# Grouped convolution with conditioning, gated FFN and residual

A Trainium2 kernel in raw Bass, and a series of changes to it. Each change is traced through the code, then its result is given.

For each of `G` channel groups the kernel transposes blocks of `x` on the tensor engine, convolves them with two Toeplitz matrices `ta` and `tb`, adds the conditioning context and stages the windows by DMA. Each group then passes through two FFN blocks, in which gate, up and down products run in three high/low passes and the residual is added before the store. Group 0's convolution and first FFN block are unrolled together with the loading, permuting, transposing and splitting of the weights; `Fori` loops then overlap one group's FFN with the next group's convolution, and the last group's second FFN block follows them. The sync, GPSIMD, tensor, scalar and vector queues are ordered only by explicit semaphores. The tensors of the closed `early` and `late` stacks share SBUF bytes with tensors allocated after them, so semaphores must also order those reuses.

## The inputs

The reference program's inputs, by name, type and shape:

~~~text
x: float32 [128, 32, 512]
cond_128: float32 [128, 128]
fside_S_0: float32 [32]
L0_cond_weight: float32 [32, 8, 9]
L0_cond_c_weight: float32 [32, 128]
L0_ffn_W_gate: float32 [1376, 512]
L0_ffn_W_up: float32 [1376, 512]
L0_ffn_W_down: float32 [512, 1376]
~~~

## The kernel

This version passes the check below.

~~~python
from contextlib import ExitStack
import concourse.bass as bass
from concourse import mybir
F32 = mybir.dt.float32
F32R = mybir.dt.float32r
BF16 = mybir.dt.bfloat16
ALU = mybir.AluOpType
ACT = mybir.ActivationFunctionType
P = 128
def adaln_ffn(nc, x, cond, bias, conv_w, ctx_w, w_gate, w_up, w_down, out):
    N, CH, L = x.shape
    _, CG, TAPS = conv_w.shape
    F = w_gate.shape[0]
    G = CH // CG
    PAD = TAPS // 2
    R = P // CG
    KC = L // P
    JJ = P // R
    WB = 4
    STEPS = L // R // WB
    TOK = WB * P
    OB = TOK // N
    FC = -(-F // P)
    HEAD_P = R - PAD
    HEAD0 = HEAD_P * CG
    HALO = TAPS - 1
    QN = HALO + R
    TB0 = (R - HALO) * CG
    ROW = L + PAD
    assert N == P and CG == 8 and R == 16 and KC == 4 and QN % 2 == 0 and CH * CG * TAPS == conv_w.shape[0] * conv_w.shape[1] * conv_w.shape[2]
    def width(fc):
        return min(P, F - fc * P)
    GATE, UP, DOWN = range(3)
    EC = 6
    E = 2 * EC
    PER_STEP = (1, 1, 1, 1, 1, 1, 1, 1)
    NPERM = 3
    PERM_AHEAD = 2
    NLATE = 4
    NDOWN = 2
    assert EC >= 3
    def late_before_up(f):
        return ([(DOWN, 0)] if f == 0 else []) + ([(GATE, f + 2)] if EC <= f + 2 < FC else [])
    def late_after_up(f):
        return ([(UP, f + 2)] if EC <= f + 2 < FC else []) + ([(DOWN, f + 1)] if f + 1 < FC else [])
    units = [(kind, fc) for fc in range(EC) for kind in (GATE, UP)]
    for f in range(FC):
        units += late_before_up(f) + late_after_up(f)
    UNITS = len(units)
    number = {unit: n for n, unit in enumerate(units)}
    def gu(v):
        return (v % 2, v // 2)
    def permuter(v):
        return "POOL" if v >= E and v % 2 == 1 else "ACT"
    def permuted(v):
        return sum(permuter(w) == permuter(v) for w in range(v + 1))
    def early_at(k):
        first = sum(PER_STEP[:k])
        return range(min(first, E), min(first + PER_STEP[k], E) if k < STEPS else E)
    with ExitStack() as ctx:
        def sb(name, shape, dt=F32, stack=ctx):
            return stack.enter_context(nc.sbuf_tensor(name, shape, dt))
        def ps(name, shape):
            return ctx.enter_context(nc.psum_tensor(name, shape, F32))
        def sem(name):
            return ctx.enter_context(nc.semaphore(name))
        wgu_hi = sb("wgu_hi", [P, KC, 2, F], F32R)
        wgu_lo = sb("wgu_lo", [P, KC, 2, F], F32R)
        with ExitStack() as early:
            w_early = sb("w_early", [P, E, ROW], F32, early)
            perm_early = sb("perm_early", [P, NPERM, L], F32, early)
            x_first = sb("x_first", [P, KC - 1, CG, P], F32, early)
        wd_hi = sb("wd_hi", [P, FC, L], F32R)
        wd_lo = sb("wd_lo", [P, FC, L], F32R)
        h_hi = sb("h_hi", [P, KC, TOK], F32R)
        h_lo = sb("h_lo", [P, KC, TOK], F32R)
        g_hi = sb("g_hi", [P, 2, TOK], F32R)
        g_lo = sb("g_lo", [P, 2, TOK], F32R)
        stage = sb("stage", [P, 2, KC, TOK])
        with ExitStack() as late:
            w_late = sb("w_late", [P, NLATE, ROW], F32, late)
            perm_late = sb("perm_late", [P, NPERM, L], F32, late)
            down_nat = sb("down_nat", [P, NDOWN, KC, P], F32, late)
        xt_hi = sb("xt_hi", [P, (2 * WB + 1) * P], F32R)
        xt_lo = sb("xt_lo", [P, (2 * WB + 1) * P], F32R)
        x_in = sb("x_in", [P, CG, P])
        x_blk = sb("x_blk", [P, WB, R, CG])
        win = sb("win", [P, JJ, P])
        head = sb("head", [P, P])
        act_f = sb("act_f", [P, TOK])
        res = sb("res", [P, OB, L])
        ctxb = sb("ctxb", [P, G, P])
        toep = sb("toep", [P, G, QN, CG])
        ta_hi = sb("ta_hi", [P, P], F32R)
        ta_lo = sb("ta_lo", [P, P], F32R)
        tb_hi = sb("tb_hi", [P, P], F32R)
        tb_lo = sb("tb_lo", [P, P], F32R)
        ident = sb("ident", [P, P])
        ctx_w_rep = res[:, 0, :].rearrange("d (g p o) -> d g p o", g=G, p=R)
        cond_nat = res[:, 1, 0:P]
        cond_t = res[:, 1, P:2 * P]
        ctx_w_nat = res[0:CH, 1, 256:384]
        conv_w_t = res[0:CG * TAPS, 1, 384:384 + 3 * CH // 2].bitcast(BF16).rearrange("k (a o) -> k a o", a=3)
        conv_w_nat = res[0:CH, 1, 432:432 + CG * TAPS]
        conv_w_rest = res[0:CG * TAPS, 2, 160:160 + 2 * CH].rearrange("k (a o) -> k a o", a=2)
        SEL_W = QN + R - 1
        select = res[0:CG * TAPS, 2, 0:CG * SEL_W // 2].bitcast(BF16).rearrange("k (s c) -> k s c", c=CG)
        bias_nat = res[0:1, 2, 320:320 + CH]
        ones = res[0:1, 2, 352:352 + P]
        bias_rep = res[0:1, 3, :].rearrange("d (g p o) -> d g p o", g=G, p=R)
        acc = ps("acc", [P, OB, L])
        gate_ps = ps("gate_ps", [P, TOK])
        up_ps = ps("up_ps", [P, TOK])
        xt_ps = ps("xt_ps", [P, WB * P])
        conv_ps = ps("conv_ps", [P, WB * P])
        small_in = sem("small_in")
        consts = sem("consts")
        setup_t = sem("setup_t")
        parts = sem("parts")
        setup_c = sem("setup_c")
        setup_mm = sem("setup_mm")
        setup_done = sem("setup_done")
        w_loaded = [sem(f"w_loaded{i}") for i in range(E)]
        late_loaded = [sem(f"late_loaded{i}") for i in range(NLATE)]
        down_loaded = [sem(f"down_loaded{i}") for i in range(NDOWN)]
        w_wrapped = sem("w_wrapped")
        w_permuted = {e: sem(f"w_permuted_{e}") for e in ("ACT", "POOL")}
        w_turned = sem("w_turned")
        w_hi_done = sem("w_hi_done")
        w_lo_done = sem("w_lo_done")
        acc_free = sem("acc_free")
        x_first_loaded = [sem(f"x_first_loaded{i}") for i in range(KC)]
        x_loaded = sem("x_loaded")
        blocking = sem("blocking")
        x_blocked = sem("x_blocked")
        x_turned = sem("x_turned")
        xt_hi_done = sem("xt_hi_done")
        xt_lo_done = sem("xt_lo_done")
        t_hi_done = sem("t_hi_done")
        t_lo_done = sem("t_lo_done")
        conv_done = sem("conv_done")
        conv_out = sem("conv_out")
        staged = [[sem(f"staged{half}_{i}") for i in range(KC)] for half in range(2)]
        h_hi_done = sem("h_hi_done")
        h_lo_done = sem("h_lo_done")
        h_read = sem("h_read")
        gate_done = sem("gate_done")
        sig_done = sem("sig_done")
        silu_done = sem("silu_done")
        up_done = sem("up_done")
        g_done = sem("g_done")
        g_hi_done = sem("g_hi_done")
        g_lo_done = sem("g_lo_done")
        g_read = sem("g_read")
        y_done = sem("y_done")
        res_loaded = [sem(f"res_loaded{i}") for i in range(OB)]
        y_stored = [sem(f"y_stored{i}") for i in range(OB)]
        def weight_views(u, wgu, wd):
            kind, fc = units[u]
            w = width(fc)
            if u < E:
                bank = acc[:, u % OB, :]
            else:
                bank = (xt_ps, conv_ps)[(u - E) % 2][:]
            if kind == DOWN:
                return wd[0:w, fc, :], bank[0:w, :]
            return wgu[:, :, kind, fc * P:fc * P + w], bank.rearrange("p (i f) -> p i f", f=P)[:, :, 0:w]
        CPG = STEPS + 1
        LD = 16
        def split3(hi_w, lo_w, hi_x, lo_x):
            return ((hi_w, hi_x), (lo_w, hi_x), (hi_w, lo_x))
        def x_place(grp, i):
            return x_first[:, i - 1] if isinstance(grp, int) and i > 0 else x_in[:]
        def load_x(eng, grp, i):
            eng.dma_start(x_place(grp, i), x[:, bass.ds(grp * CG, CG), i * P:(i + 1) * P]
                          ).then_inc(x_first_loaded[i] if isinstance(grp, int) else x_loaded, LD)
        def blocks(grp, k):
            if isinstance(grp, int) and k % 2 == 1:
                return act_f[:].rearrange("n (b r c) -> n b r c", b=WB, r=R)
            return x_blk
        def copy_block(copy, grp, k):
            r0 = (k % 2) * WB * R
            copy(blocks(grp, k)[:, :, :, :], x_place(grp, k // 2)[:, :, r0:r0 + WB * R]
                 .rearrange("n c (b r) -> n b r c", r=R)).then_inc(x_blocked, 1)
        def w_nat(v):
            return w_early[:, v, :] if v < E else w_late[:, (v - E) % NLATE, :]
        def w_perm(v):
            return perm_early[:, v % NPERM, :] if v < E else perm_late[:, (v - E) % NPERM, :]
        def permute_w(eng, copy, v):
            w = width(v // 2)
            eng.wait_ge(w_wrapped, v + 1)
            if v >= E + NPERM or NPERM <= v < E:
                eng.wait_ge(w_turned, number[gu(v - NPERM)] + 1)
            elif v >= E:
                eng.wait_ge(conv_done, CPG)
            copy(w_perm(v)[0:w].rearrange("f (i p j) -> f i p j", i=KC, p=R),
                 w_nat(v)[0:w, PAD:ROW].rearrange("f (i j p) -> f i p j", i=KC, p=R)
                 ).then_inc(w_permuted[permuter(v)], 1)
        def load_w(eng, v):
            kind, fc = gu(v)
            w = width(fc)
            if v >= E + NLATE:
                eng.wait_ge(w_turned, number[gu(v - NLATE)] + 1)
            elif v == E:
                eng.wait_ge(conv_done, CPG)
            done = w_loaded[v] if v < E else late_loaded[(v - E) % NLATE]
            eng.dma_start(w_nat(v)[0:w, 0:L], (w_gate, w_up)[kind][fc * P:fc * P + w, :]).then_inc(done, LD)
        def windows(grp, i):
            if isinstance(grp, int) and i in (1, 2):
                return res[:, 2 * i - 2:2 * i, :].rearrange("p a (w n) -> p (a w) n", n=P)
            return win
        block = ctx.enter_context(nc.Block())
        @block.sync
        def _(sp):
            def stage_chunk(grp, i):
                sp.wait_ge(conv_out, CPG * grp + 2 * i + 3)
                for o in range(CG):
                    sp.dma_start(stage[:, o // OB, i, (o % OB) * P:(o % OB + 1) * P],
                                 windows(grp, i)[o:P:CG, :, :]).then_inc(staged[o // OB][i], LD)
            def load_res(blk):
                for tt in range(OB):
                    sp.dma_start(res[:, tt, :], x[:, bass.ds(blk * OB + tt, 1), :]).then_inc(res_loaded[tt], LD)
            def store_y(blk, last=False):
                for tt in range(OB):
                    sp.wait_ge(acc_free, OB * blk + tt + 1)
                    sp.dma_start(out[:, bass.ds(blk * OB + tt, 1), :], res[:, tt, :]).then_inc(y_stored[tt], LD)
                for tt in range(OB):
                    sp.wait_ge(y_stored[tt], LD * (blk + 1))
                if not last:
                    load_res(blk + 1)
            def load_down(fc):
                w = width(fc)
                if fc >= NDOWN:
                    sp.wait_ge(w_turned, number[DOWN, fc - NDOWN] + 1)
                sp.dma_start(down_nat[:, fc % NDOWN, :, 0:w], w_down[:, fc * P:fc * P + w].rearrange("(q d) f -> d q f", d=P)
                             ).then_inc(down_loaded[fc % NDOWN], LD)
            sp.dma_start(conv_w_nat, conv_w.rearrange("o c k -> o (c k)")).then_inc(small_in, LD)
            sp.dma_start(ctx_w_nat, ctx_w).then_inc(small_in, LD)
            sp.dma_start(cond_nat, cond).then_inc(small_in, LD)
            sp.dma_start(bias_nat, bias.rearrange("(a o) -> a o", a=1)).then_inc(small_in, LD)
            load_x(sp, 0, 0)
            for i in range(1, KC):
                load_w(sp, 2 * i - 2)
                load_w(sp, 2 * i - 1)
                load_x(sp, 0, i)
            for v in range(2 * KC - 2, E):
                load_w(sp, v)
            for i in range(KC):
                stage_chunk(0, i)
            for v in range(E, E + NLATE):
                load_w(sp, v)
            for half in range(2):
                sp.wait_ge(staged[half][KC - 1], LD * OB)
            for fc in range(NDOWN):
                load_down(fc)
            for i in (1, 2):
                for half in range(2):
                    sp.wait_ge(staged[half][i], LD * OB)
            load_res(0)
            for kind, fc in units[E:]:
                if kind == DOWN and fc >= NDOWN:
                    load_down(fc)
                elif kind != DOWN and 2 * fc + kind >= E + NLATE:
                    load_w(sp, 2 * fc + kind)
            sp.wait_ge(w_turned, UNITS)
            def iteration(g, conv):
                if conv:
                    sp.wait_ge(x_blocked, STEPS * (g + 1))
                    load_x(sp, g + 1, 0)
                store_y(2 * g)
                if conv:
                    for i in range(KC):
                        if i < KC - 1:
                            sp.wait_ge(x_blocked, STEPS * (g + 1) + 2 * i + 2)
                            load_x(sp, g + 1, i + 1)
                        if i == 0:
                            sp.wait_ge(h_lo_done, 2 * KC * (g + 1))
                        stage_chunk(g + 1, i)
                store_y(2 * g + 1, last=not conv)
            with sp.Fori(0, G - 1) as g:
                iteration(g, True)
            iteration(G - 1, False)
        @block.gpsimd
        def _(pool):
            pool.memset(ident[:], 0.0).then_inc(consts, 1)
            pool.memset(res[0:CG * TAPS, 2, 0:CG * SEL_W // 2], 0.0).then_inc(consts, 1)
            pool.memset(ones, 1.0).then_inc(consts, 1)
            pool.memset(tb_hi[:, 0:TB0].bitcast(F32), 0.0).then_inc(consts, 1)
            pool.memset(tb_lo[:, 0:TB0].bitcast(F32), 0.0).then_inc(consts, 1)
            pool.wait_ge(consts, 5)
            pool.affine_select(out=ident[:], in_=ident[:], compare_op=ALU.not_equal, fill=1.0, base=0,
                               pattern=[[-1, P]], channel_multiplier=1).then_inc(consts, 1)
            sel = select[:, R - 1:R - 1 + TAPS, :]
            pool.affine_select(out=sel, in_=sel, compare_op=ALU.not_equal, fill=1.0, base=0,
                               pattern=[[-1, TAPS], [-TAPS, CG]], channel_multiplier=1).then_inc(consts, 1)
            def block_x(grp, k):
                if isinstance(grp, int):
                    pool.wait_ge(x_first_loaded[k // 2], LD)
                elif k % 2 == 0:
                    pool.wait_ge(x_loaded, LD * (KC * (grp - 1) + k // 2 + 1))
                if not isinstance(grp, int):
                    pool.wait_ge(x_turned, STEPS * grp + k)
                elif k == 1:
                    pool.wait_ge(x_blocked, 1)
                else:
                    pool.wait_ge(x_turned, k - 1)
                pool.sem_inc(blocking, 1)
                copy_block(pool.tensor_copy, grp, k)
            def wrap_w(v):
                if v < E:
                    pool.wait_ge(w_loaded[v], LD)
                else:
                    pool.wait_ge(late_loaded[(v - E) % NLATE], LD * ((v - E) // NLATE + 1))
                w = width(v // 2)
                pool.tensor_copy(w_nat(v)[0:w, L:ROW], w_nat(v)[0:w, 0:PAD]).then_inc(w_wrapped, 1)
            for v in range(PERM_AHEAD):
                wrap_w(v)
            for k in range(STEPS + 1):
                if k < STEPS - 1:
                    block_x(0, k + 1)
                for u in early_at(k):
                    if u + PERM_AHEAD < E:
                        wrap_w(u + PERM_AHEAD)
            for v in range(E, 2 * FC):
                wrap_w(v)
                if permuter(v) == "POOL":
                    permute_w(pool, pool.tensor_copy, v)
            with pool.Fori(0, G - 1) as g:
                for k in range(STEPS):
                    block_x(g + 1, k)
        @block.tensor
        def _(pe):
            def setup_transposes():
                pe.wait_ge(consts, 7)
                pe.wait_ge(small_in, 4 * LD)
                pe.transpose(xt_ps[0:CG * TAPS, 0:CH], conv_w_nat, ident[0:CH, 0:CH])
                pe.transpose(xt_ps[:, P:P + CH], ctx_w_nat, ident[0:CH, 0:CH])
                pe.transpose(xt_ps[:, 2 * P:3 * P], cond_nat, ident[:]).then_inc(setup_t, 1)
            def setup_products():
                pe.wait_ge(setup_c, 1)
                for q in range(QN):
                    bank, at = (gate_ps, up_ps)[q // (QN // 2)], (q % (QN // 2)) * CH
                    first = QN - 1 - q
                    for n in range(3):
                        mm = pe.matmul(bank[:, at:at + CH], select[:, first:first + R, :], conv_w_t[:, n, :],
                                       start=n == 0, stop=n == 2)
                mm.then_inc(setup_mm, 1)
                for g in range(G):
                    pe.matmul(conv_ps[:, g * P:(g + 1) * P], ctx_w_rep[:, g, :, :], cond_t, start=True, stop=False)
                    mm = pe.matmul(conv_ps[:, g * P:(g + 1) * P], bias_rep[:, g, :, :], ones, start=False, stop=True)
                mm.then_inc(setup_mm, 1)
            def turn_x(grp, k):
                pe.wait_ge(x_blocked, STEPS * grp + k + 1)
                if isinstance(grp, int) and k == 0:
                    pe.wait_ge(setup_c, 1)
                else:
                    pe.wait_ge(xt_lo_done, STEPS * grp + k)
                for b in range(WB):
                    mm = pe.transpose(xt_ps[:, b * P:(b + 1) * P], blocks(grp, k)[:, b, :, :], ident[:])
                mm.then_inc(x_turned, 1)
            def conv_head(grp):
                pe.wait_ge(t_lo_done, grp + 1)
                pe.wait_ge(xt_lo_done, STEPS * grp + 1)
                if isinstance(grp, int):
                    pe.wait_ge(setup_done, 2)
                else:
                    pe.wait_ge(conv_out, CPG * grp)
                passes = split3(tb_hi, tb_lo, xt_hi, xt_lo)
                for n, (t, v) in enumerate(passes):
                    mm = pe.matmul(conv_ps[:, 0:P], t[:], v[:, 0:P], start=n == 0, stop=n == 2)
                mm.then_inc(conv_done, 1)
            def conv_step(grp, k):
                pe.wait_ge(conv_out, CPG * grp + k + 1)
                at = (k % 2) * WB * P
                for n, (t, v) in enumerate(split3(ta_hi, ta_lo, xt_hi, xt_lo)):
                    pe.matmul(conv_ps[:], t[:], v[:, at:at + WB * P], start=n == 0, stop=False)
                cols = (WB if k < STEPS - 1 else WB - 1) * P
                for n, (t, v) in enumerate(split3(tb_hi, tb_lo, xt_hi, xt_lo)):
                    if n == 0:
                        pe.wait_ge(xt_hi_done, STEPS * grp + min(k + 2, STEPS))
                    elif n == 2:
                        pe.wait_ge(xt_lo_done, STEPS * grp + min(k + 2, STEPS))
                    mm = pe.matmul(conv_ps[:, 0:cols], t[:], v[:, at + P:at + P + cols], start=False, stop=n == 2)
                mm.then_inc(conv_done, 1)
            def turn_w(u):
                kind, fc = units[u]
                w = width(fc)
                _, bank = weight_views(u, wgu_hi, wd_hi)
                if u >= E + 2:
                    pe.wait_ge(w_lo_done, u - 1)
                elif u == E:
                    pe.wait_ge(xt_lo_done, STEPS)
                elif u == E + 1:
                    pe.wait_ge(conv_out, CPG)
                elif u >= OB:
                    pe.wait_ge(w_lo_done, u - OB + 1)
                if kind == DOWN:
                    pe.wait_ge(down_loaded[fc % NDOWN], LD * (fc // NDOWN + 1))
                    for dq in range(KC):
                        mm = pe.transpose(bank[:, dq * P:(dq + 1) * P], down_nat[:, fc % NDOWN, dq, 0:w], ident[:])
                else:
                    v = 2 * fc + kind
                    pe.wait_ge(w_permuted[permuter(v)], permuted(v))
                    for i in range(KC):
                        mm = pe.transpose(bank[:, i, :], w_perm(v)[0:w, i * P:(i + 1) * P], ident[0:w, 0:w])
                mm.then_inc(w_turned, 1)
            def product(bank, which, f, chunks=range(KC), fresh_at=None, last_read=False, new_w=False):
                w = width(f)
                if new_w:
                    pe.wait_ge(w_lo_done, number[which, f] + 1)
                for i in chunks:
                    if fresh_at is not None:
                        pe.wait_ge(h_lo_done, fresh_at + i + 1)
                    for n, (wt, hv) in enumerate(split3(wgu_hi, wgu_lo, h_hi, h_lo)):
                        mm = pe.matmul(bank[0:w, :], wt[:, i, which, f * P:f * P + w], hv[:, i, :],
                                       start=i == 0 and n == 0, stop=i == KC - 1 and n == 2)
                    if last_read and i < KC - 1:
                        mm.then_inc(h_read, 1)
                return mm
            def down(t, blk, half, f, new_w=False):
                pe.wait_ge(g_lo_done, t + 1)
                if new_w:
                    pe.wait_ge(w_lo_done, number[DOWN, f] + 1)
                w = width(f)
                for tt in range(OB):
                    if f == 0 and not new_w:
                        pe.wait_ge(acc_free, OB * blk - OB + tt + 1)
                    at = slice(tt * P, (tt + 1) * P)
                    for n, (gs, wt) in enumerate(((g_hi, wd_hi), (g_hi, wd_lo), (g_lo, wd_hi))):
                        mm = pe.matmul(acc[:, tt, :], gs[0:w, (half * FC + f) % 2, at], wt[0:w, f, :], start=f == 0 and n == 0, stop=f == FC - 1 and n == 2)
                    if f == FC - 1 and tt < OB - 1:
                        mm.then_inc(y_done, 1)
                mm.then_inc(g_read, 1)
            setup_transposes()
            turn_x(0, 0)
            setup_products()
            for k in range(STEPS):
                if k < STEPS - 1:
                    turn_x(0, k + 1)
                for u in early_at(k):
                    turn_w(u)
                if k == 0:
                    conv_head(0)
                conv_step(0, k)
            for u in early_at(STEPS):
                turn_w(u)
            product(gate_ps, GATE, 0, range(KC - 1), fresh_at=0, new_w=True)
            product(up_ps, UP, 0, range(KC - 1), new_w=True)
            product(gate_ps, GATE, 0, [KC - 1], fresh_at=0).then_inc(gate_done, 1)
            product(up_ps, UP, 0, [KC - 1]).then_inc(up_done, 1)
            def ffn_block(g, half, conv, new_w=False):
                blk = 2 * g + half
                for f in range(FC):
                    t = blk * FC + f
                    nf = (f + 1) % FC
                    more = conv or half == 0 or f < FC - 1
                    if more:
                        pe.wait_ge(silu_done, t + 1)
                        product(gate_ps, GATE, nf, fresh_at=KC * (blk + 1) if nf == 0 else None,
                                new_w=new_w and nf > 0).then_inc(gate_done, 1)
                    if new_w:
                        for unit in late_before_up(f):
                            turn_w(number[unit])
                    if conv and half == 1 and f == 0:
                        pe.wait_ge(w_lo_done, UNITS)
                    if conv and half == 1 and f < STEPS:
                        turn_x(g + 1, f)
                    if more:
                        pe.wait_ge(g_done, t + 1)
                        product(up_ps, UP, nf, last_read=nf == FC - 1, new_w=new_w and nf > 0).then_inc(up_done, 1)
                    if new_w:
                        for unit in late_after_up(f):
                            turn_w(number[unit])
                    if conv and half == 1 and f == 0:
                        conv_head(g + 1)
                    if conv and half == 1 and 1 <= f <= STEPS:
                        conv_step(g + 1, f - 1)
                    down(t, blk, half, f, new_w=new_w)
            ffn_block(0, 0, True, new_w=True)
            with pe.Fori(0, G - 1) as g:
                ffn_block(g, 1, True)
                ffn_block(g + 1, 0, True)
            ffn_block(G - 1, 1, False)
        @block.scalar
        def _(act):
            def hi(dst, src):
                return act.activation(dst, src, ACT.Copy)
            def split_toep(grp):
                if isinstance(grp, int):
                    act.wait_ge(setup_done, 1)
                else:
                    act.wait_ge(conv_done, CPG * grp)
                hi(ta_hi[:], toep[:, bass.ds(grp, 1), HALO:QN, :])
                hi(tb_hi[:, TB0:P], toep[:, bass.ds(grp, 1), 0:HALO, :]).then_inc(t_hi_done, 1)
            def split_x(grp, k):
                if k >= 2:
                    act.wait_ge(conv_done, CPG * grp + k)
                elif not isinstance(grp, int):
                    act.wait_ge(conv_done, CPG * grp)
                act.wait_ge(x_turned, STEPS * grp + k + 1)
                at = (k % 2) * WB * P
                last = hi(xt_hi[:, at:at + WB * P], xt_ps[:])
                if k % 2 == 0 and k > 0:
                    last = hi(xt_hi[:, 2 * WB * P:], xt_ps[:, 0:P])
                last.then_inc(xt_hi_done, 1)
            def split_w(u):
                act.wait_ge(w_turned, u + 1)
                dst, src = weight_views(u, wgu_hi, wd_hi)
                hi(dst, src).then_inc(w_hi_done, 1)
            def split_h(grp, half, first=False):
                blk = 2 * grp + half
                for i in range(KC):
                    act.wait_ge(staged[half][i], LD * OB * (grp + 1))
                    if first:
                        pass
                    elif i < KC - 1:
                        act.wait_ge(h_read, (KC - 1) * (blk - 1) + i + 1)
                    else:
                        act.wait_ge(up_done, FC * blk)
                    hi(h_hi[:, i, :], stage[:, half, i, :]).then_inc(h_hi_done, 1)
            def sigmoid(s, f, first=False):
                act.wait_ge(gate_done, s + 1)
                if not first:
                    act.wait_ge(g_lo_done, s)
                w = width(f)
                act.activation(act_f[0:w, :], gate_ps[0:w, :], ACT.Sigmoid).then_inc(sig_done, 1)
            def split_g(s, f, slot, unused=False):
                act.wait_ge(g_done, s + 1)
                if not unused:
                    act.wait_ge(g_read, s - 1)
                w = width(f)
                hi(g_hi[0:w, slot, :], act_f[0:w, :]).then_inc(g_hi_done, 1)
            def weights(u):
                if u + PERM_AHEAD < E:
                    permute_w(act, hi, u + PERM_AHEAD)
                split_w(u)
            act.wait_ge(consts, 7)
            act.activation(head[0:1, 0:1], ones[0:1, 0:1], ACT.Sigmoid)
            act.wait_ge(x_first_loaded[0], LD)
            copy_block(hi, 0, 0)
            split_x(0, 0)
            for v in range(PERM_AHEAD):
                permute_w(act, hi, v)
            split_toep(0)
            for k in range(STEPS):
                if k < STEPS - 1:
                    split_x(0, k + 1)
                for u in early_at(k):
                    weights(u)
            for u in early_at(STEPS):
                weights(u)
            split_h(0, 0, first=True)
            sigmoid(0, 0, first=True)
            split_g(0, 0, 0, unused=True)
            def ffn_block(g, half, conv, new_w=False):
                for f in range(FC):
                    s, nf = (2 * g + half) * FC + f + 1, (f + 1) % FC
                    if conv or half == 0 or f < FC - 1:
                        sigmoid(s, nf)
                        if new_w:
                            for unit in late_before_up(f):
                                split_w(number[unit])
                        if conv and half == 1 and f == 0:
                            split_toep(g + 1)
                        if conv and half == 1 and f < STEPS:
                            split_x(g + 1, f)
                        if nf == FC - 1 and half == 0:
                            split_h(g, 1)
                        if nf == FC - 1 and half == 1 and conv:
                            split_h(g + 1, 0)
                        split_g(s, nf, (half * FC + f + 1) % 2, unused=new_w and f == 0)
                        if new_w:
                            for unit in late_after_up(f):
                                split_w(number[unit])
                            if EC <= f + 3 < FC:
                                permute_w(act, hi, 2 * (f + 3))
            ffn_block(0, 0, True, new_w=True)
            with act.Fori(0, G - 1) as g:
                ffn_block(g, 1, True)
                ffn_block(g + 1, 0, True)
            ffn_block(G - 1, 1, False)
        @block.vector
        def _(dve):
            def lo(dst, src, hi_part):
                return dve.tensor_tensor(dst, src, hi_part.bitcast(F32), ALU.subtract)
            def turn_small():
                dve.wait_ge(setup_t, 1)
                for n in range(3):
                    rest = xt_ps[0:CG * TAPS, 0:CH] if n == 0 else conv_w_rest[:, n - 1, :]
                    dve.tensor_copy(conv_w_t[:, n, :], rest).then_inc(parts, 1)
                    if n < 2:
                        dve.wait_ge(parts, 2 * n + 1)
                        dve.tensor_tensor(conv_w_rest[:, n, :], rest, conv_w_t[:, n, :], ALU.subtract).then_inc(parts, 1)
                        dve.wait_ge(parts, 2 * n + 2)
                dve.tensor_copy(cond_t, xt_ps[:, 2 * P:3 * P])
                dve.tensor_copy(ctx_w_rep, xt_ps[:, P:P + CH].rearrange("d (g a o) -> d g a o", g=G, a=1)
                                .broadcast_to([P, G, R, CG]))
                dve.wait_ge(small_in, 4 * LD)
                dve.tensor_copy(bias_rep, bias_nat.rearrange("d (g a o) -> d g a o", g=G, a=1)
                                .broadcast_to([1, G, R, CG])).then_inc(setup_c, 1)
            def read_toep():
                dve.wait_ge(setup_mm, 1)
                for n, bank in enumerate((gate_ps, up_ps)):
                    q0 = n * (QN // 2)
                    last = dve.tensor_copy(toep[:, :, q0:q0 + QN // 2, :],
                                           bank[:, 0:QN // 2 * CH].rearrange("p (q g o) -> p g q o", g=G, o=CG))
                last.then_inc(setup_done, 1)
            def read_ctx():
                dve.wait_ge(setup_mm, 2)
                dve.tensor_copy(ctxb[:].rearrange("p g n -> p (g n)"), conv_ps[:]).then_inc(setup_done, 1)
            def split_toep(grp):
                if isinstance(grp, int):
                    dve.wait_ge(setup_done, 1)
                dve.wait_ge(t_hi_done, grp + 1)
                lo(ta_lo[:].rearrange("p (q o) -> p q o", o=CG), toep[:, bass.ds(grp, 1), HALO:QN, :],
                   ta_hi[:].rearrange("p (q o) -> p q o", o=CG))
                lo(tb_lo[:, TB0:P], toep[:, bass.ds(grp, 1), 0:HALO, :], tb_hi[:, TB0:P]).then_inc(t_lo_done, 1)
            def split_x(grp, k):
                dve.wait_ge(xt_hi_done, STEPS * grp + k + 1)
                at = (k % 2) * WB * P
                last = lo(xt_lo[:, at:at + WB * P], xt_ps[:], xt_hi[:, at:at + WB * P])
                if k % 2 == 0 and k > 0:
                    last = lo(xt_lo[:, 2 * WB * P:], xt_ps[:, 0:P], xt_hi[:, 2 * WB * P:])
                last.then_inc(xt_lo_done, 1)
            def split_w(u):
                dve.wait_ge(w_hi_done, u + 1)
                dst, src = weight_views(u, wgu_lo, wd_lo)
                hi_part, _ = weight_views(u, wgu_hi, wd_hi)
                lo(dst, src, hi_part).then_inc(w_lo_done, 1)
            def read_head(grp):
                if isinstance(grp, int):
                    dve.wait_ge(setup_done, 2)
                dve.wait_ge(conv_done, CPG * grp + 1)
                dve.tensor_tensor(head[HEAD0:P, :], conv_ps[HEAD0:P, 0:P], ctxb[HEAD0:P, bass.ds(grp, 1), :],
                                  ALU.add).then_inc(conv_out, 1)
            def read_conv(grp, k):
                i = k // 2
                for half in range(2):
                    if k % 2 == 0 and isinstance(grp, int):
                        if i == KC - 1:
                            dve.wait_ge(staged[half][0], LD * OB)
                    elif k % 2 == 0 and i > 0:
                        dve.wait_ge(staged[half][i - 1], LD * OB * (grp + 1))
                    elif k % 2 == 0:
                        dve.wait_ge(staged[half][KC - 1], LD * OB * grp)
                dve.wait_ge(conv_done, CPG * grp + k + 2)
                to = windows(grp, i)
                w0, n = (k % 2) * WB, WB if k < STEPS - 1 else WB - 1
                last = dve.tensor_tensor(to[:, w0:w0 + n, :], conv_ps[:, 0:n * P].rearrange("p (w n) -> p w n", w=n),
                                         ctxb[:, bass.ds(grp, 1), :].broadcast_to([P, n, P]), ALU.add)
                if k == STEPS - 1:
                    dve.tensor_tensor(to[0:HEAD0, JJ - 1, :], conv_ps[0:HEAD0, n * P:(n + 1) * P],
                                      ctxb[0:HEAD0, bass.ds(grp, 1), :], ALU.add)
                    dve.wait_ge(conv_out, CPG * grp + 1)
                    last = dve.tensor_copy(to[HEAD0:P, JJ - 1, :], head[HEAD0:P, :])
                last.then_inc(conv_out, 1)
            def split_h(blk, half):
                for i in range(KC):
                    dve.wait_ge(h_hi_done, KC * blk + i + 1)
                    lo(h_lo[:, i, :], stage[:, half, i, :], h_hi[:, i, :]).then_inc(h_lo_done, 1)
            def silu(s, f):
                dve.wait_ge(sig_done, s + 1)
                w = width(f)
                dve.tensor_tensor(act_f[0:w, :], gate_ps[0:w, :], act_f[0:w, :], ALU.mult).then_inc(silu_done, 1)
            def gated(s, f):
                dve.wait_ge(up_done, s + 1)
                dve.wait_ge(silu_done, s + 1)
                w = width(f)
                dve.tensor_tensor(act_f[0:w, :], up_ps[0:w, :], act_f[0:w, :], ALU.mult).then_inc(g_done, 1)
            def split_g(s, f, slot):
                dve.wait_ge(g_hi_done, s + 1)
                w = width(f)
                lo(g_lo[0:w, slot, :], act_f[0:w, :], g_hi[0:w, slot, :]).then_inc(g_lo_done, 1)
            def add_residual(blk):
                for tt in range(OB):
                    dve.wait_ge(res_loaded[tt], LD * (blk + 1))
                    if tt < OB - 1:
                        dve.wait_ge(y_done, (OB - 1) * blk + tt + 1)
                    else:
                        dve.wait_ge(g_read, FC * (blk + 1))
                    dve.tensor_tensor(res[:, tt, :], acc[:, tt, :], res[:, tt, :], ALU.add).then_inc(acc_free, 1)
            turn_small()
            split_x(0, 0)
            read_toep()
            split_toep(0)
            read_ctx()
            for k in range(STEPS):
                if k < STEPS - 1:
                    split_x(0, k + 1)
                for u in early_at(k):
                    split_w(u)
                if k == 0:
                    read_head(0)
                read_conv(0, k)
            for u in early_at(STEPS):
                split_w(u)
            split_h(0, 0)
            silu(0, 0)
            gated(0, 0)
            split_g(0, 0, 0)
            def ffn_block(g, half, conv, new_w=False):
                blk = 2 * g + half
                for f in range(FC):
                    s, nf = blk * FC + f + 1, (f + 1) % FC
                    if conv or half == 0 or f < FC - 1:
                        silu(s, nf)
                        if new_w:
                            for unit in late_before_up(f):
                                split_w(number[unit])
                        if conv and half == 1 and f == 0:
                            split_toep(g + 1)
                        if conv and half == 1 and f < STEPS:
                            split_x(g + 1, f)
                        if nf == FC - 1 and (half == 0 or conv):
                            split_h(blk + 1, 1 - half)
                        gated(s, nf)
                        if conv and half == 1 and f == 0:
                            read_head(g + 1)
                        if conv and half == 1 and 1 <= f <= STEPS:
                            read_conv(g + 1, f - 1)
                        split_g(s, nf, (half * FC + f + 1) % 2)
                        if new_w:
                            for unit in late_after_up(f):
                                split_w(number[unit])
                add_residual(blk)
            ffn_block(0, 0, True, new_w=True)
            with dve.Fori(0, G - 1) as g:
                ffn_block(g, 1, True)
                ffn_block(g + 1, 0, True)
            ffn_block(G - 1, 1, False)
_INS = ["x", "cond_128", "fside_S_0", "L0_cond_weight", "L0_cond_c_weight", "L0_ffn_W_gate", "L0_ffn_W_up", "L0_ffn_W_down"]
def kernel(**inputs):
    import numpy as np
    import concourse.bacc as bacc
    from concourse.bass_utils import run_bass_kernel_spmd
    nc = bacc.Bacc("TRN2", target_bir_lowering=False, num_devices=1)
    arrays, args = {}, []
    for name in _INS:
        a = np.ascontiguousarray(inputs[name])
        arrays[f"in_{name}"] = a
        args.append(nc.dram_tensor(f"in_{name}", a.shape, mybir.dt.from_np(a.dtype), kind="ExternalInput").ap())
    args.append(nc.dram_tensor("out_y", inputs["x"].shape, F32, kind="ExternalOutput").ap())
    adaln_ffn(nc, *args)
    r = run_bass_kernel_spmd(nc, [arrays], core_ids=[0])
    return r.results[0]["out_y"]
~~~

## The check

Each version is built for the chip and then run in the instruction-level simulator with its race detector on. The run must end, and the outputs must be finite and agree with the reference within bounds. A version can fail by a data race (a PSUM bank conflict among them), a semaphore race, a deadlock, NaN or inf, wrong values, a read of memory that it has not written, or a refusal by the build. The simulator fills memory that was never written with NaN and refuses most reads of bytes that still belong to an earlier tile.

## Change 1, to the kernel above

~~~diff
--- before.py
+++ after.py
@@ -300,9 +300,7 @@
                     pool.wait_ge(x_loaded, LD * (KC * (grp - 1) + k // 2 + 1))
                 if not isinstance(grp, int):
                     pool.wait_ge(x_turned, STEPS * grp + k)
-                elif k == 1:
-                    pool.wait_ge(x_blocked, 1)
-                else:
+                elif k >= 2:
                     pool.wait_ge(x_turned, k - 1)
                 pool.sem_inc(blocking, 1)
                 copy_block(pool.tensor_copy, grp, k)
~~~

The change drops the wait on `x_blocked` that `block_x` made on the GPSIMD queue before copying block 1 of group 0, and keeps the `x_turned` waits for later blocks. Two things are to be checked: whether `act_f` is free when block 1 is copied into it, and whether `x_blocked` reaching 1 tells `turn_x(0, 0)` that the scalar queue's copy into `x_blk` has finished.

For `grp` = 0 and `k` = 1, `blocks` returns a view of `act_f`. Outside the odd block copies `act_f` is written by `sigmoid`, `silu` and `gated`; the first of these waits for `gate_done`, which the tensor queue raises after all of group 0's convolution. Block 1 finds `act_f` free.

`x_blocked` has two producers. The scalar queue's `copy_block(hi, 0, 0)` fills `x_blk` and adds 1, and each copy in `block_x` also adds 1. `turn_x(0, 0)` waits for `x_blocked` >= 1 and then reads `x_blk`.

Ahead of block 1 the GPSIMD queue waits only for `consts`, `w_loaded[0]`, `w_loaded[1]` and `x_first_loaded[0]`. None of these follows the scalar copy or the tensor queue's wait. If the GPSIMD copy finishes first, it alone lifts `x_blocked` from 0 to 1, and `turn_x(0, 0)` transposes `x_blk` while the scalar queue is still writing it. The count 1 no longer names its producer, so the two updates of `x_blocked` race for that wait.

Verdict: it fails with a semaphore race.

Result: the version failed with a semaphore race.

~~~text
SemaphoreRace: Pool (I-410) increments semaphore 138:x_blocked from 1 to 2 and is not ordered after PE (I-569)'s wait for it >= 1, which can be met by Activation (I-3017) (incremented it to 1) and also by this update: on hardware the wait may pass after either.
~~~

## Change 2, to the kernel above

~~~diff
--- before.py
+++ after.py
@@ -408,7 +408,7 @@
                 w = width(f)
                 if new_w:
                     pe.wait_ge(w_lo_done, number[which, f] + 1)
-                for i in chunks:
+                for i in range(KC):
                     if fresh_at is not None:
                         pe.wait_ge(h_lo_done, fresh_at + i + 1)
                     for n, (wt, hv) in enumerate(split3(wgu_hi, wgu_lo, h_hi, h_lo)):
~~~

The change makes `product` loop over all `KC` chunks whatever its `chunks` argument says, so the opening split calls on `gate_ps` and `up_ps` each run the full sum. Two things are to be checked: whether the second full pass over each bank replaces the first pass's sum, and whether waiting for all of `h_lo_done` in the first call leaves the tensor queue free of a cycle.

Only the four opening calls pass a `chunks` argument; every other call already used `range(KC)`. Each opening call now runs chunks 0 to 3, with `start` true at `i == 0 and n == 0` and `stop` true at `i == 3` and `n == 2`. The Trainium skill (PSUM — Partial Sum Buffer) says that a first matmul clears the written bits of its bank on the quadrants it writes and overwrites; here it writes 128 partitions by 512 columns, a whole bank. The second pass therefore starts its sum afresh. Of the opening calls only the second pair raises `gate_done` and `up_done`, so no reader sees the first sum.

The first call now waits for `h_lo_done` up to 4, which also covers the `up_ps` call queued behind it, which makes no such wait. Those increments come from the vector queue's `split_h(0, 0)`, fed by the scalar queue's `split_h(0, 0, first=True)`, which skips `h_read` and `up_done` and waits for `staged[0][i]`. The last `stage_chunk` needs `conv_out` >= 9, which rests on `conv_step(0, 7)`, already issued ahead of the products together with every early `turn_w`. No circle forms.

Verdict: it passes the check.

Result: the version passed the check.

## Change 3, to the kernel above

~~~diff
--- before.py
+++ after.py
@@ -31,7 +31,7 @@
     def width(fc):
         return min(P, F - fc * P)
     GATE, UP, DOWN = range(3)
-    EC = 6
+    EC = 5
     E = 2 * EC
     PER_STEP = (1, 1, 1, 1, 1, 1, 1, 1)
     NPERM = 3
~~~

The change lowers `EC` from 6 to 5, so `E` becomes 10 and chunk 5's gate and up weights take the late path. Two things are to be checked: whether the `w_turned`, `w_wrapped` and `late_loaded` waits for the renumbered units can all be met in each queue's order, and whether the moved boundary keeps every reuse of `w_early`, `perm_early`, `w_late` and `perm_late` bytes ordered.

With `E` = 10, `early_at` yields units 0 to 9, and `wrap_w` covers v = 0 to 9 before the late v = 10. The late units run DOWN 0 to 3 as 10 to 13, then GATE 5 = 14, UP 5 = 15, DOWN 4 = 16. The scalar queue permutes v = 10 at f = 2, GPSIMD permutes v = 11, and the tensor queue turns both at f = 3, one trip before f = 4 multiplies by chunk 5. The sync queue preloads v = 10 to 13 and then follows `units[E:]`; every load there waits on a lower-numbered unit, so all queues advance in unit order.

`load_w(sp, 14)` reuses slot 0 of `w_late` after GATE 5 is turned, and `permute_w` of v = 13 reuses slot 0 of `perm_late` after that same unit. First uses wait for `conv_done` >= 9: `permute_w` at v = 10 to 12, and `load_w` at v = 10 with 11 to 13 queued behind it. Bytes of `w_early` and `perm_early` are next written as `wd_hi` and `wd_lo` from unit 10 on, whose `split_w` waits for `w_turned` >= 11, after units 0 to 9 were permuted and turned; `turn_w(10)` also waits for `xt_lo_done` >= 8, so `x_first` has been read by then.

Verdict: it passes the check.

Result: the version passed the check.

## Change 4, to the kernel above

~~~diff
--- before.py
+++ after.py
@@ -356,7 +356,7 @@
                 else:
                     pe.wait_ge(xt_lo_done, STEPS * grp + k)
                 for b in range(WB):
-                    mm = pe.transpose(xt_ps[:, b * P:(b + 1) * P], blocks(grp, k)[:, b, :, :], ident[:])
+                    mm = pe.transpose(xt_ps[:, b * P:(b + 1) * P], x_blk[:, b, :, :], ident[:])
                 mm.then_inc(x_turned, 1)
             def conv_head(grp):
                 pe.wait_ge(t_lo_done, grp + 1)
@@ -370,6 +370,7 @@
                     mm = pe.matmul(conv_ps[:, 0:P], t[:], v[:, 0:P], start=n == 0, stop=n == 2)
                 mm.then_inc(conv_done, 1)
             def conv_step(grp, k):
+                pe.wait_ge(xt_lo_done, STEPS * grp + min(k + 2, STEPS))
                 pe.wait_ge(conv_out, CPG * grp + k + 1)
                 at = (k % 2) * WB * P
                 for n, (t, v) in enumerate(split3(ta_hi, ta_lo, xt_hi, xt_lo)):
~~~

The change makes `turn_x` transpose from `x_blk` at every step and adds a wait on `xt_lo_done` at the top of `conv_step`. Two things are to be checked: whether the earlier wait in `conv_step` can be met without work that comes after it, and whether `x_blk` holds the block that `copy_block` wrote for each `grp` and `k` that `turn_x` reads.

`conv_step(0, k)` now waits at its top for `xt_lo_done` >= `min(k + 2, STEPS)`. The increment comes from `split_x(0, k + 1)`, whose `turn_x(0, k + 1)` the tensor queue issues before that step. On the scalar side that split asks for `conv_done` >= k + 1 when k >= 1, which is the head plus steps 0 to k - 1, also issued earlier. In the later groups `turn_x(g + 1, f)` likewise precedes `conv_step(g + 1, f - 1)`. The wait can be met.

`copy_block(pool.tensor_copy, 0, 1)` writes block 1 into `act_f`, because `blocks(0, 1)` returns that view. `turn_x(0, 1)` now reads `x_blk` after `x_blocked` >= 2 and `xt_lo_done` >= 1, which cover only blocks 0 and 1. The GPSIMD queue copies block 2 from `x_first` into `x_blk` once `x_turned` >= 1, that is, after `turn_x(0, 0)` alone. Nothing orders this write against the read by `turn_x(0, 1)`. Even without the overlap, `x_blk` would hold block 0 there, so block 1 is never transposed.

Verdict: it fails with a data race.

Result: the version failed with a data race.

~~~text
RaceCondition: Single-core race (core 0)
READ(x_blk) without proper synchronization with prior op WRITE(x_blk) which is Pool instruction #17, but this READ is only synchronized with Pool instructions through #15.
Prior Instruction I-417 :  PL TensorCopy out=[dt.float32@x_blk_set:[[512, 128], [1, 512]]] in=[dt.float32@x_first_set:[[3072, 128], [1, 64], [128, 8]]]  update:S[x_blocked]++1
Current Instruction I-658 :  PE Matmult wait:S[xt_lo_done]>=1 out=[dt.float32@xt_ps_set:[[512, 128], [1, 128]]] in=[dt.float32@ident_set:[[128, 128], [1, 128]], dt.float32@x_blk_set:[[512, 128], [1, 128]]] start_tensor_calc=True stop_tensor_calc=True is_transpose=True tile_size=(128, 128) tile_position=(0, 0) 
~~~
